# A change to a kernel

A Trainium2 kernel in raw Bass. Each change is traced through the code before it is run; then its result is given, and at the end why.

## The inputs

The reference program's inputs, by name, type and shape:

~~~text
x: float32 [2, 256, 256]
ctx_768: float32 [2, 4096, 192]
mask_BxS_bf1: bool [2, 256]
mask_BxS2_bf1: bool [2, 4096]
L0_xattn_Wq: float32 [256, 256]
L0_xattn_bq: float32 [256]
L0_xattn_Wk: float32 [192, 256]
L0_xattn_bk: float32 [256]
L0_xattn_Wv: float32 [192, 256]
L0_xattn_bv: float32 [256]
L0_xattn_Wo: float32 [256, 256]
L0_xattn_bo: float32 [256]
L0_attn_Uq: float32 [8, 32, 32]
L0_attn_Vq: float32 [8, 32, 32]
L0_attn_bq: float32 [8, 32]
L0_attn_Uk: float32 [8, 32, 32]
L0_attn_Vk: float32 [8, 32, 32]
L0_attn_bk: float32 [8, 32]
L0_attn_Uv: float32 [8, 32, 32]
L0_attn_Vv: float32 [8, 32, 32]
L0_attn_bv: float32 [8, 32]
L0_ffn_gate_w: float32 [16, 256]
L0_ffn_w1: float32 [16, 256, 128]
L0_ffn_w3: float32 [16, 256, 128]
L0_ffn_w2: float32 [16, 128, 256]
L1_xattn_Wq: float32 [256, 128]
L1_xattn_Wk: float32 [192, 128]
L1_xattn_Wv: float32 [192, 256]
L1_xattn_W_film_in: float32 [256, 512]
L1_xattn_b_film_in: float32 [512]
L1_xattn_W_film_out: float32 [256, 512]
L1_xattn_b_film_out: float32 [512]
L1_xattn_g_norm_in: float32 [256]
L1_xattn_b_norm_in: float32 [256]
L1_xattn_g_norm_out: float32 [256]
L1_xattn_b_norm_out: float32 [256]
L1_xattn_g_ffn: float32 [256]
L1_xattn_b_ffn: float32 [256]
L1_xattn_W1: float32 [256, 1024]
L1_xattn_b1: float32 [1024]
L1_xattn_W2: float32 [1024, 256]
L1_xattn_b2: float32 [256]
L1_xattn_log_dt: float32 [256]
L1_xattn_A_re: float32 [256, 64]
L1_xattn_A_im: float32 [256, 64]
L1_xattn_C_re: float32 [256, 64]
L1_xattn_C_im: float32 [256, 64]
L1_xattn_D_skip: float32 [256]
L1_xattn_mod_gate: float32 []
L1_attn_W_Q: float32 [8, 256, 32]
L1_attn_W_K: float32 [8, 256, 32]
L1_attn_W_V: float32 [8, 256, 32]
L1_attn_W_G: float32 [256, 256]
L1_attn_W_O: float32 [256, 256]
L1_attn_gn_weight: float32 [256]
L1_attn_gn_bias: float32 [256]
L1_ffn_W: float32 [32, 256, 256]
L1_ffn_b: float32 [32, 256]
L1_ffn_ids: int32 [8]
L1_ffn_weights: float32 [8]
~~~

## The kernel

This version passes the check below. Parts that the changes do not touch are left out, as marked.

~~~python
import math
import numpy as np
import concourse.bass as bass
from concourse import mybir
F32 = mybir.dt.float32
BF16 = mybir.dt.bfloat16
F32R = mybir.dt.float32r
I32 = mybir.dt.int32
U8 = mybir.dt.uint8
BYTES = {F32: 4, F32R: 4, BF16: 2, I32: 4, U8: 1}
ALU = mybir.AluOpType
ACT = mybir.ActivationFunctionType
# ... lines 13 to 17 left out
NB = 2
S = 256
T = NB * S
NT = T // P
S2 = 4096
H0, D0 = 16, 16
BLK = 512
NBB = S2 // BLK
NBLK = NB * NBB
NH = NB * H0
NCH = S2 // P
# ... lines 29 to 37 left out
    def up(self, ins, by=1):
        self.n += by
        return ins.then_inc(self.sem, by)
    def at(self, n):
        return self.sem, self.base + n
# ... lines 43 to 73 left out
def build(nc, ins, out):
    pe, act, dve, pool, sp = nc.tensor, nc.scalar, nc.vector, nc.gpsimd, nc.sync
# ... lines 76 to 83 left out
    def phase_begins(at=None):
# ... lines 85 to 108 left out
    bank = nc.alloc_psum_tensor("bank", [P, 8, 512], F32)
# ... lines 110 to 114 left out
    xn = sb("xn", [P, NT, D])
    xT = sb("xT", [P, 2, T])
# ... lines 117 to 133 left out
        ident_made.up(pool.affine_select(out=ident[:, :], in_=ident[:, :], compare_op=ALU.not_equal, fill=1.0,
                                         base=0, pattern=[[-1, P]], channel_multiplier=1))
# ... lines 136 to 161 left out
    def turn_scalar(k, banks=(0, 1)):
        for kt in range(2):
            act.wait_ge(*turned.at(2 * k + kt + 1))
            xT_made.up(act.copy(xT[:, kt, :], bank[:, banks[kt], :]))
# ... lines 166 to 179 left out
    NSTATE, LA, LB = 64, 32, 8
    W2S = 2 * NSTATE
    HALVINGS = 10
    LATER = END - 2 * S2 * 4 - 4 * 4 * DC * 4
    below = spot[0]
    spot[0] = LATER
    Bp = [sb(f"Bp{c}", [P, 4, LB, 32]) for c in "ri"]
    spot[0] = END - 2 * S2 * 4
    Ap = [sb(f"Ap{c}", [P, 4, LA, 32]) for c in "ri"]
# ... lines 189 to 239 left out
    def s4_scalar():
        for k, dst in enumerate(s4_dst):
# ... lines 242 to 244 left out
            s4T_made.up(act.copy(dst[:, :], bank[:, 7, k % 4 * P:(k % 4 + 1) * P]))
# ... lines 246 to 249 left out
    ks = [None, sb("ks1", [P, S2], F32R)]
    spot[0] = LATER + 2 * 4 * LB * 32 * 4
    qs = [sb(f"qs{j}", [P, S], F32R) for j in range(3)]
    nmax = sb("nmax", [P, 2, P], F32R)
    assert spot[0] <= END - 2 * S2 * 4
    spot[0] = END - S2 * 4
    kfirst = sb("kfirst", [P, S2], F32R)
# ... lines 257 to 285 left out
    k_parts_d = nc.dram_tensor("k_parts_d", [NB * D, 2, S2], F32).ap()
    k1_parts_d = nc.dram_tensor("k1_parts_d", [NB * P, 2, S2], F32).ap()
# ... lines 288 to 321 left out
        for name, at, n in WEIGHTS:
# ... lines 323 to 375 left out
    def keys_scalar():
# ... lines 377 to 381 left out
        def split_turned(n):
# ... lines 383 to 386 left out
            c_high.up(act.copy(ch[j][:, :], bank[:, 0, :]))
            c_high.up(act.copy(c2[j][0:DCM, :], bank[0:DCM, 1, :]))
        def copy_values(n, h):
# ... lines 390 to 393 left out
            v_copied.up(act.copy(V[:, c0:c0 + 2, :, 0:D0], bank[:, 5, :].rearrange("p (c h d) -> p c h d", c=2, h=H0)))
        def key_high(n, m):
# ... lines 396 to 400 left out
            else:
                kh_done.up(act.copy(kparts[n % 2][:, m, 0, :], bank[:, 2 + m, :]))
        act.wait_ge(*w_in_f.at(16 * 9))
        w_high.up(act.copy(w1h[:, :], wraw1[:, :]))
        w_high.up(act.copy(w2h[:, :], wraw2[:, :]))
        split_turned(0)
        act.wait_ge(*bias_in.at(32))
        for n in range(NBLK):
# ... lines 409 to 412 left out
            if n in (3, 4):
                act.wait_ge(*turned.at(n - 2))
                xT_made.up(act.copy(xT[:, n - 3, :], bank[:, 7, :]))
# ... lines 416 to 444 left out
    def keys_vector():
# ... lines 446 to 488 left out
        for n in range(NBLK):
# ... lines 490 to 504 left out
            if n == 1:
                norm_apply(xn, x)
# ... lines 507 to 512 left out
    def keys_tensor():
# ... lines 514 to 522 left out
        def turn_tokens(kt):
# ... lines 524 to 527 left out
            for i in range(NT):
                t = pe.transpose(bank[:, 7, i * P:(i + 1) * P], xn[:, i, kt * P:(kt + 1) * P], ident[:, :])
            turned.up(t)
        def queries(mt):
# ... lines 532 to 535 left out
            for kt in range(2):
                t = pe.matmul(bank[:, 7, :], wq[:, kt, mt * P:(mt + 1) * P], xT[:, kt, :], start=(kt == 0), stop=(kt == 1))
# ... lines 538 to 629 left out
    ks[0] = sb("ks0", [P, S2], F32R)
    s1, s2 = (sb(n, [P, 4, LA // 4, 32]) for n in ("s1", "s2"))
    assert spot[0] <= kparts_at + 2 * 3 * 2 * BLK * 4
    pT = sb("pT", [P, 8, 2 * S])
    sums = sb("sums", [P, NP_ - 1, P])
# ... lines 635 to 662 left out
    place = {what: at for at, what in enumerate(passing)}
    def powers_pool():
# ... lines 665 to 703 left out
        keep(Ap[0][:, :, 0, :], AR)
        keep(Ap[1][:, :, 0, :], AI)
        keep(Bp[0][:, :, 1, :], a[0][:, :])
        keep(Bp[1][:, :, 1, :], a[1][:, :])
        gps.then(pool.memset(Bp[0][:, :, 0, :], 1.0))
        gps.then(pool.memset(Bp[1][:, :, 0, :], 0.0))
# ... lines 710 to 714 left out
        def extend(pw, m, cur):
            zb = [q[:, :].rearrange("p (q a g) -> p q a g", q=4, a=1).to_broadcast([P, 4, min(m, LA // 4), 32]) for q in zz[cur]]
            for lo in range(0, m, LA // 4):
                n = min(m, LA // 4)
# ... lines 719 to 722 left out
        for m in (2, 4):
            cur = square(cur)
            extend(Bp, m, cur)
        for m in (1, 2, 4, 8, 16):
            cur = square(cur)
            extend(Ap, m, cur)
        powers_made.up(pool.tensor_scalar(Bp[1][:, :, :, :], Bp[1][:, :, :, :], -1.0, 0.0, ALU.mult, ALU.add))
# ... lines 730 to 737 left out
        at = place[p, "rows"]
# ... lines 739 to 750 left out
        at = place[p, "rows"]
# ... lines 752 to 781 left out
    def heads_tensor():
# ... lines 783 to 864 left out
        def project_batch(b):
# ... lines 866 to 869 left out
            for i in (2 * b, 2 * b + 1):
                for kt in range(2):
                    t = pe.matmul(bank[:, 3, i % 2 * D:(i % 2 + 1) * D], xT[:, kt, i * P:(i + 1) * P], wo[:, kt, :],
# ... lines 873 to 877 left out
        for p in range(NP_):
            for j in range(16):
                scores(p, j)
                for what in ahead(p, j):
                    if what[1] != "rows":
                        pass_on(*what)
                weigh_half(16 * p + j)
                for what in ahead(p, j):
                    if what[1] == "rows":
                        pass_on(*what)
# ... lines 888 to 901 left out
    def heads_scalar():
# ... lines 903 to 908 left out
        def sum_out(p):
# ... lines 910 to 912 left out
            oT_copied.up(act.copy(oT[:, :], bank[:, 7, :]))
# ... lines 914 to 921 left out
        xT_made.up(act.copy(xT[:, :, S:2 * S], bank[:, 1, :].rearrange("p (k n) -> p k n", k=2)))
    def heads_vector():
# ... lines 924 to 959 left out
        def add_batch(b):
            if b == 0:
                dve.wait_ge(*turned.at(3))
                xT_made.up(dve.tensor_copy(xT[:, :, 0:S], bank[:, 1, :].rearrange("p (k n) -> p k n", k=2)))
# ... lines 964 to 989 left out
    m8, mrow = sb("m8", [P, NB * S2 // P], U8), sb("mrow", [P, NB * S2 // P])
# ... lines 991 to 1004 left out
    mask_d = nc.dram_tensor("mask_d", [NB, S2], F32).ap()
# ... lines 1006 to 1012 left out
    def expert_high(e):
        j = e % WB
        act.wait_ge(*w_in[j].at(48 * (e // WB + 1)))
        wh_split.up(act.copy(w13p[j][:, 0, :, :, :], w13[j][:, :, :, :]))
        wh_split.up(act.copy(w2p[j][:, 0, :], w2e[j][:, :]))
# ... lines 1018 to 1082 left out
    def low_tensor():
        pe.wait_ge(*ln_made.at(4 * 2))
        turn_tensor(tokens_of(xn))
# ... lines 1086 to 1095 left out
        for m in range(2):
            pe.wait_ge(*xT_made.at(5 + m))
            for k in range(2):
                for h in range(4):
                    r = slice(h * DA, (h + 1) * DA)
                    t = pe.matmul(bank[r, 4 + 2 * m + k, :], lowW[r, k, m, :], xT[r, m, :], start=True, stop=True)
                low_up.up(t)
        for i in range(NT):
            for m in range(2):
                for h in range(4):
                    r, at = slice(h * DA, (h + 1) * DA), (2 * i + m) * DA
                    t = pe.matmul(bank[:, h, at:at + DA], xT[r, m, i * P:(i + 1) * P], lowW[r, 2, m, :],
# ... lines 1108 to 1196 left out
    def low_scalar():
# ... lines 1198 to 1200 left out
        lowW_copied.up(act.copy(lowW[:, :, :, :].rearrange("p c m d -> p (c m d)"), bank[:, 2, 0:6 * DA]))
# ... lines 1202 to 1211 left out
        vA_made.up(act.copy(vA[:, :, :, :].rearrange("p i (m h) d -> p h (i m) d", m=2),
                            bank[:, 0:4, 0:S].rearrange("p h (n d) -> p h n d", d=DA)))
        act.wait_ge(*wv_turned.at(1))
        wvT_made.up(act.copy(wvT[:, :, :].rearrange("p k c -> p (k c)"), bank[:, 5, 0:2 * DC]))
        wvT_made.up(act.copy(gwT[:, :, :].rearrange("p a b -> p (a b)"), bank[:, 5, 2 * DC:2 * DC + 2 * NE]))
        def copy_maxima(b, at):
            act.wait_ge(*mA_turned.at(b + 1))
            mT_made.up(act.copy(mT[:, b * S:(b + 1) * S], bank[:, at, 0:S]))
# ... lines 1220 to 1236 left out
        for k in range(2):
            act.wait_ge(*wvf_made.at(k + 1))
            wvf_copied.up(act.copy(wvf1[:, k, :], bank[:, 6 + k, :]))
    def low_vector():
        norm_stats(x)
        norm_apply(xn, x)
# ... lines 1243 to 1308 left out
    def moe_tensor():
        film_products(1, 4, (0,))
        pe.wait_ge(*ln_made.at(4 * 3))
        turn_tensor(tokens_of(xn))
        film_products(1, 4, (1,))
        pe.wait_ge(*xT_made.at(8))
        for i in range(NT):
            for kt in range(2):
                t = pe.matmul(bank[:, 7, i * NE:(i + 1) * NE], xT[:, kt, i * P:(i + 1) * P], gwT[:, kt, :],
                              start=(kt == 0), stop=(kt == 1))
        lg_made.up(t)
        def up(e):
            b0 = 2 * (e % 3)
            pe.wait_ge(*wh_split.at(2 * e + 1))
            pe.wait_ge(*wl_split.at(2 * e + 1))
            if e >= 3:
                pe.wait_ge(*hid_done.at(e - 2))
            for k in range(2):
                for n, (wp, xp) in enumerate(PRODUCTS):
                    for kt in range(2):
                        t = pe.matmul(bank[:, b0 + k, :], w13p[e % WB][:, wp, k, kt, :], xTp[:, xp, kt, :],
                                      start=(n == 0 and kt == 0), stop=(n == 2 and kt == 1))
            gu_made.up(t)
# ... lines 1332 to 1357 left out
    def moe_scalar():
        norm_scalar(2)
        def copy_film(k):
            act.wait_ge(*wvf_made.at(3 + k))
            wvf_copied.up(act.copy(wvf2[:, k, :], bank[0:DCM, 4 + k, :]))
        copy_film(0)
        for kt in range(2):
            act.wait_ge(*turned.at(2 * 3 + kt + 1))
            xT_made.up(act.copy(xT[:, kt, :], bank[:, kt, :]))
            xh_split.up(act.copy(xTp[:, 0, kt, :], bank[:, kt, :]))
# ... lines 1368 to 1376 left out
        def high(e):
# ... lines 1378 to 1380 left out
            hh_split.up(act.copy(hidp[e % 3][:, 0, :], hid[e % 2][:, :]))
# ... lines 1382 to 1389 left out
    def moe_vector():
        norm_vector(xn, x)
# ... lines 1392 to 1414 left out
        vec.then(dve.tensor_tensor(weight[:, :, :], prob[:, :, 0:NE], rest[:, :, 0:NE], ALU.subtract))
        for i in range(NT):
            vec.do(dve.tensor_scalar(weight[:, i, :], weight[:, i, :], den[:, i:i + 1], None, ALU.mult))
        vec.wait()
        def times_gate(e):
            dve.wait_ge(*gate_done.at(e + 1))
            if e >= 2:
                dve.wait_ge(*hh_split.at(e - 1))
            hid_done.up(dve.tensor_tensor(hid[e % 2][:, :], bank[:, 2 * (e % 3) + 1, :], gate[e % 2][:, :], ALU.mult))
        def low(e):
            dve.wait_ge(*hh_split.at(e + 1))
            hl_split.up(dve.tensor_tensor(hidp[e % 3][:, 1, :], hid[e % 2][:, :], hidp[e % 3][:, 0, :], ALU.subtract))
        def add(e):
            if e:
                dve.wait_ge(*y_added.at(NT * e))
            for i in range(NT):
                if i % 2 == 0:
                    dve.wait_ge(*y_made.at(2 * e + i // 2 + 1))
                y_added.up(dve.scalar_tensor_tensor(x[:, i, :], bank[:, 6 + i // 2, (i % 2) * D:(i % 2 + 1) * D],
                                                    weight[:, i, e:e + 1], x[:, i, :], ALU.mult, ALU.add))
        for e in range(2):
            times_gate(e)
            low(e)
        for e in range(NE):
            if e + 2 < NE:
                times_gate(e + 2)
            add(e)
            if e + 2 < NE:
                low(e + 2)
        dve.wait_ge(*y_added.at(NT * NE))
    run(moe_sync, moe_vector, moe_pool, moe_scalar, moe_tensor)
    phase_ends()
    phase_ends()
    H1, D1, KTOP = 4, 32, 32
    MASK_ROW = 3 * D1
    NROW1 = MASK_ROW + 1
    NTL, NGRP = NB * 2 * H1, NB * 2
    xkeep_d = nc.dram_tensor("xkeep_d", [2, P, NT, D], F32).ap()
    K_d = nc.dram_tensor("K_d", [S, D], F32).ap()
    film_in, tabs_in, vecs_in, ff_in, ff2_in, KT_in = (flag(n) for n in (
        "film_in", "tabs_in", "vecs_in", "ff_in", "ff2_in", "KT_in"))
    phase_begins()
    HID = 4 * D
    MT = HID // P
    NAMES = ("g_norm_out", "b_norm_out", "D_skip", "b2")
    K1s = [sb(f"K1s{h}", [P, S2], F32R) for h in range(H1)]
    ahead_top = spot[0]
    spot[0] = ahead_top - H1 * S2 * 4
    tabs = sb("tabs", [P, 4, 2, S])
    wvf1, wvf2 = sb("wvf1_", [P, 2, 2 * D]), sb("wvf2_", [DCM, 2, 2 * D])
    gb = sb("gb", [P, 2, 2 * D])
    vecs = sb("vecs", [P, len(NAMES), D])
    W1 = sb("W1", [P, 2, HID])
    xh = sb("xh", [P, NT, D])
    c0T = [sb("c0T1", [P, T]), sb("c0T2", [DCM, T])]
    W2 = sb("W2", [P, MT, D])
    xt = sb("xt", [P, NT, D])
    KT = sb("KT", [P, 2, D])
    mgate = sb("mgate", [P, 1])
    b1 = sb("b1", [P, MT])
    gcol = sb("gcol", [P, 2, 2])
    assert spot[0] <= ahead_top
    spot[0] = ahead_top
    qs1 = sb("qs1", [P, NB * H1, S], F32R)
    total = [sb("total0", [P, S2])]
    work = [sb(f"work{i}", [P, S2]) for i in range(3)]
    prepared = spot[0]
    spot[0] = prepared - S2 * 4
    xt_, xh_, norm_in = sb("xt_", [P, NT, D]), sb("xh_", [P, NT, D]), sb("norm_in", [P, 2, D])
    assert spot[0] <= prepared
    spot[0] = LATER + 2 * 4 * LB * 32 * 4
    wq1, wq3 = sb("wq1", [P, 2, P]), sb("wq3", [P, 2 * H1, 3, D1])
    assert spot[0] <= END - 2 * S2 * 4
    spot[0] = prepared
    k1_in = [[flag(f"k1_in{h}{k}") for k in range(4)] for h in range(H1)]
    wq1_in, norm_in_in, wq3_made, qone_made, q1_made, q1_high, q1_low, xh_made1, x_kept = (flag(n) for n in (
        "wq1_in", "norm_in_in", "wq3_made", "qone_made", "q1_made", "q1_high", "q1_low", "xh_made1", "x_kept"))
    def load_keys1(b, h, k):
        cols = slice(k * 1024, (k + 1) * 1024)
        r = slice(b * P + h * D1, b * P + (h + 1) * D1)
# ... lines 1495 to 1515 stand in the diff
            load_keys1(0, 0, k)
        for k, n in enumerate(("g_norm_in", "b_norm_in")):
            norm_in_in.up(sp.dma_start(norm_in[:, k, :], row("L1_xattn_" + n).to_broadcast([P, D])), 16)
        for h in range(1, H1):
            for k in range(4):
                load_keys1(0, h, k)
        sp.wait_ge(*xh_made1.at(2))
        for k, a in enumerate((xt_, xh_)):
            x_kept.up(sp.dma_start(xkeep_d[k], a[:, :, :]), 16)
    def prep_pool():
        qone_made.up(pool.memset(qs1[MASK_ROW:NROW1, :, :].bitcast(F32), 1.0))
        pool.wait_ge(*wq1_in.at(16))
        pool.wait_ge(*qone_made.at(1))
        wq3_made.up(pool.tensor_scalar(wq3[:, :, :, :], wq1[:, :, :].rearrange("p k (h a d) -> p (k h) a d", h=H1, a=1)
                                       .to_broadcast([P, 2 * H1, 3, D1]), 1.0, 0.0, ALU.mult, ALU.add))
        pool.wait_ge(*norm_in_in.at(32))
        pool.wait_ge(*wq3_made.at(1))
        pool.wait_ge(*ln_made.at(4 * 5))
        xh_made1.up(pool.tensor_tensor(xh_[:, :, :], xh_[:, :, :], norm_in[:, 0:1, :].to_broadcast([P, NT, D]), ALU.mult))
        pool.wait_ge(*xh_made1.at(1))
        xh_made1.up(pool.tensor_tensor(xh_[:, :, :], xh_[:, :, :], norm_in[:, 1:2, :].to_broadcast([P, NT, D]), ALU.add))
    def prep_tensor():
        pe.wait_ge(*ln_made.at(4 * 4))
        turn_tensor(tokens_of(xt_))
        pe.wait_ge(*wq3_made.at(1))
        pe.wait_ge(*xT_made.at(10))
    def query_product(h):
        for kt in range(2):
            t = pe.matmul(bank[0:MASK_ROW, 4 + h, :], wq3[:, kt * H1 + h, :, :].rearrange("p a d -> p (a d)"), xT[:, kt, :],
                          start=(kt == 0), stop=(kt == 1))
        q1_made.up(t)
    def query_high(h):
        act.wait_ge(*q1_made.at(h + 1))
        q1_high.up(act.activation(qs1[0:MASK_ROW, h:NB * H1:H1, :], bank[0:MASK_ROW, 4 + h, :].rearrange("p (b s) -> p b s", b=NB),
                                  ACT.Identity, scale=1.0 / math.sqrt(D1)))
    def query_low(h):
        low = slice(2 * D1, MASK_ROW)
        dve.wait_ge(*q1_high.at(h + 1))
        q1_low.up(dve.scalar_tensor_tensor(qs1[low, h:NB * H1:H1, :], bank[low, 4 + h, :].rearrange("p (b s) -> p b s", b=NB),
                                           1.0 / math.sqrt(D1), qs1[low, h:NB * H1:H1, :], ALU.mult, ALU.subtract))
    def prep_scalar():
        norm_scalar(3)
        turn_scalar(4)
        norm_scalar(4)
    def prep_vector():
        norm_vector(xt_, x)
# ... lines 1562 to 1569 stand in the diff
    LOW, FAR = -3e38, 1e30
    STEEP = 2.0 ** 66
    below = sb("below", [P, S2], BF16)
    minus = sb("minus", [P, P], BF16)
    cand = sb("cand", [P, NG, 8])
    cleft = sb("cleft", [P, NG * 8])
    top = [sb(f"top{j}", [P, KTOP]) for j in range(2)]
    count, steep = sb("count", [P, 1]), sb("steep", [P, 2])
    worst, over = sb("worst", [P, 1]), sb("over", [P, 1])
    over_i = [sb(f"over_i{j}", [1, 1], I32) for j in range(2)]
    ntop, steep_thr = sb("ntop", [P, 2]), sb("steep_thr", [P, 2])
    etop = sb("etop", [P, KTOP])
    ssum, lsum, ebias = (sb(n, [P, 2]) for n in ("ssum", "lsum", "ebias"))
    tm8 = sb("tm8", [P, NT], U8)
    tmask = sb("tmask", [P, NT])
    assert spot[0] <= LATER, spot[0] - LATER
    spot[0] = LATER
    cn = [sb(f"cn{j}", [P, 4, DC]) for j in range(NCN)]
    total += [sb(f"total{i}", [P, S2]) for i in (1, 2)]
    aT = [xT[:, j, :].rearrange("p (c q) -> p c q", c=4) for j in range(2)]
    c0 = xn[:, :, 0:DC]
    ctxn_d = ins["ctx_768"].rearrange("b (c p) d -> b p c d", p=P)
    flagged = dve.alloc_register("flagged")
    minus_made = flag("minus_made")
    cn_in = [flag(f"cn_in{j}") for j in range(NCN)]
    s_made, s_taken, sel, over_made, over_summed, over_in, exact, picked = (flag(n) for n in (
        "s_made", "s_taken", "sel", "over_made", "over_summed", "over_in", "exact", "picked"))
    lsum_made, ebias_made, added, below_made, steep_usual, e_summed = (flag(n) for n in (
        "lsum_made", "ebias_made", "added", "below_made", "steep_usual", "e_summed"))
    late_added = flag("late_added")
    total_turned, aT_made, c0_made, c0_copied, tm_in, tmask_made, c0_turned, c0T_made = (flag(n) for n in (
        "total_turned", "aT_made", "c0_made", "c0_copied", "tm_in", "tmask_made", "c0_turned", "c0T_made"))
    def home(t):
        return total[t // H1 % 3] if t % H1 == 0 else work[(3 * (t // H1) + t % H1 - 1) % 3]
    def nth_added(t):
        return 3 * (t // H1) + t % H1
    LAST = NTL - 1
    LATE = NTL - 2
    def pieces_of(s, k):
        return ([("cut", s - 2, k)] * (2 <= s <= NTL) + [("new", s + 1, k)] * (s + 1 < NTL)
                + [("cut", LAST, k - 1)] * (s == NTL and k > 0))
    order = [("new", 0, k) for k in range(4)]
    for s in range(NTL + 1):
        for k in range(4):
            order += pieces_of(s, k)
    order += [("cut", LAST, 3)]
    nth = {what: at for at, what in enumerate(order)}
    quads = {}
    for grp in range(NGRP - 1):
        first = 4 * grp + 6
        spots = [(first + j // 2, j % 2 * 2) for j in range(NQ)]
        if grp == NGRP - 2:
# ... lines 1622 to 1636 stand in the diff
            cn_in[at % NCN].up(sp.dma_start(cn[at % NCN][:, :, :],
                                            ctxn_d[at // (2 * NQ)][:, at % NQ * 4:at % NQ * 4 + 4, :]), 16)
        for at in range(NCN):
            load_context(at)
        def after_cut(t):
            sp.wait_ge(*s_made.at(nth["cut", t, 3] + 1))
        at = NCN
        for s in range(6, NTL + 1):
            if s < 6 + H1:
                for k in range(4):
                    sp.wait_ge(*s_made.at(nth["cut", s - 2, k] + 1))
                    load_keys1(1, s - 6, k)
            if s == NTL - 1:
                after_cut(LAST - 3)
                for k in range(4):
                    tabs_in.up(sp.dma_start(tabs[:, k, :, :], ins["dft"][k].rearrange("(t p) n -> p t n", p=P)), 16)
            if s == NTL:
                after_cut(LAST - 2)
                film_in.up(sp.dma_start(wvf1[:, :, :], wvf_d[0:P]), 16)
                film_in.up(sp.dma_start(wvf2[:, :, :], wvf_d[P:DC]), 16)
                for k, n in enumerate(("in", "out")):
                    film_in.up(sp.dma_start(gb[:, k, :], row("L1_xattn_b_film_" + n).to_broadcast([P, 2 * D])), 16)
                for k, n in enumerate(NAMES):
                    vecs_in.up(sp.dma_start(vecs[:, k, :], row("L1_xattn_" + n).to_broadcast([P, D])), 16)
            for k in range(4):
                if 4 * s + k in quads:
                    load_context(at)
                    at += 1
        after_cut(LAST - 1)
        sp.wait_ge(*x_kept.at(32))
        film_in.up(sp.dma_start(xh[:, :, :], xkeep_d[1]), 16)
        ff_in.up(sp.dma_start(W1[:, :, :], halves("L1_xattn_W1")), 16)
        after_cut(LAST)
        film_in.up(sp.dma_start(mgate[:, :], ins["L1_xattn_mod_gate"].rearrange("(a n) -> a n", a=1).to_broadcast([P, 1])), 16)
        sp.wait_ge(*K_stored.at(16 * 8))
        KT_in.up(sp.dma_start(KT[:, :, :], K_d.rearrange("(t p) d -> p t d", p=P)), 16)
        while at < NQ * NGRP:
            load_context(at)
            at += 1
        vecs_in.up(sp.dma_start(xt[:, :, :], xkeep_d[0]), 16)
        for k, n in enumerate(("g_ffn", "b_ffn")):
            ff_in.up(sp.dma_start(gcol[:, k, :], ins["L1_xattn_" + n].rearrange("(k p) -> p k", p=P)), 16)
        ff_in.up(sp.dma_start(b1[:, :], ins["L1_xattn_b1"].rearrange("(k p) -> p k", p=P)), 16)
        ff2_in.up(sp.dma_start(W2[:, :, :], halves("L1_xattn_W2")), 16)
    def best_tensor():
        def piece(what, t, k):
            b, qt, h = t // 8, t // H1 % 2, t % H1
            at = nth[what, t, k]
            q = slice(qt * P, (qt + 1) * P)
            b0 = 2 * (at % 3)
            if what == "new" and t < H1 and k == 0:
                pe.wait_ge(*q1_low.at(t + 1))
            if what == "new":
                pe.wait_ge(*k1_in[h][k].at(64 * (b + 1)))
            else:
                pe.wait_ge(*below_made.at(4 * t + k + 1))
            if at >= 3:
                pe.wait_ge(*s_taken.at(at - 2))
            for c in range(2):
                keys = slice((2 * k + c) * 512, (2 * k + c + 1) * 512)
                m = pe.matmul(bank[:, b0 + c, :], qs1[0:NROW1, b * H1 + h, q], K1s[h][0:NROW1, keys],
                              start=True, stop=(what == "new"))
                if what == "cut":
                    m = pe.matmul(bank[:, b0 + c, :], minus[:, :], below[:, keys], start=False, stop=True)
            s_made.up(m)
        def sum_over(t):
            pe.wait_ge(*over_made.at(t + 1))
            if t:
                pe.wait_ge(*over_in.at(t))
            pe.wait_ge(*aT_made.at(total_turned.n))
            over_summed.up(pe.matmul(bank[0:1, 6, 0:1], over[:, :], ones[:, 0:1], start=True, stop=True))
        def turn_quad(grp, n):
            at = NQ * grp + n
            if grp < NGRP - 1:
                pe.wait_ge(*added.at(4 * (3 * grp + 2) + n // 2 + 1))
            else:
                pe.wait_ge(*late_added.at(4 + n // 2 + 1))
            if at:
                pe.wait_ge(*aT_made.at(at))
            pe.wait_ge(*over_in.at(over_summed.n))
            for c in range(4):
                k0 = (4 * n + c) * P
                m = pe.transpose(bank[:, 6, c * P:(c + 1) * P], total[grp % 3][:, k0:k0 + P], ident[:, :])
            total_turned.up(m)
        def weigh_quad(grp, n):
            at = NQ * grp + n
            pe.wait_ge(*aT_made.at(at + 1))
            pe.wait_ge(*cn_in[at % NCN].at(16 * (at // NCN + 1)))
            if n == 0 and grp:
                pe.wait_ge(*c0_copied.at(grp))
            for c in range(4):
                m = pe.matmul(bank[:, 7, grp % 2 * 256:grp % 2 * 256 + DC], aT[at % 2][:, c, :], cn[at % NCN][:, c, :],
                              start=(n == 0 and c == 0), stop=(n == NQ - 1 and c == 3))
            c0_made.up(m)
        pe.wait_ge(*qone_made.at(1))
        query_product(0)
        query_product(1)
        piece("new", 0, 0)
        piece("new", 0, 1)
        query_product(2)
        pe.wait_ge(*q1_low.at(2))
        piece("new", 0, 2)
        piece("new", 0, 3)
        query_product(3)
# ... lines 1741 to 1758 stand in the diff
                turn_quad(*quads[g])
            if g + 1 in quads and g not in quads:
                turn_quad(*quads[g + 1])
        piece("cut", LAST, 3)
        for n in range(NQ):
            turn_quad(NGRP - 1, n)
            if n:
                weigh_quad(NGRP - 1, n - 1)
        weigh_quad(NGRP - 1, NQ - 1)
        for i in range(NT):
            pe.wait_ge(*c0_copied.at(i + 1))
            for k, (lo, n) in enumerate(((0, P), (P, DCM))):
                m = pe.transpose(bank[0:n, 4 + k, i * P:(i + 1) * P], c0[:, i, lo:lo + n], ident[:, :])
                if i == NT - 1:
                    c0_turned.up(m)
    def best_scalar():
        def copy_scores(t, k):
            at = nth["new", t, k]
            b0 = 2 * (at % 3)
            act.wait_ge(*s_made.at(at + 1))
            if t % H1 == 0 and t >= 3 * H1:
                act.wait_ge(*total_turned.at(NQ * (t // H1 - 2)))
            if t == 3:
                act.wait_ge(*x_kept.at(32))
            if t % H1 and nth_added(t) > 3:
                act.wait_ge(*added.at(4 * (nth_added(t) - 4) + k + 1))
            s_taken.up(act.copy(home(t)[:, k * 1024:(k + 1) * 1024], bank[:, b0:b0 + 2, :].rearrange("p c n -> p (c n)")))
        def sum_best(t):
            j = t % 2
            e_summed.up(act.activation(etop[:, :], top[j][:, :], ACT.Exp, bias=ntop[:, j:j + 1], accum_out=ssum[:, j:j + 1]))
        def log_sum(t):
            j = t % 2
            act.wait_ge(*e_summed.at(t + 1))
            lsum_made.up(act.activation(lsum[:, j:j + 1], ssum[:, j:j + 1], ACT.Ln, scale=float(H1)))
        def exp_bias(t):
            j = t % 2
            act.wait_ge(*lsum_made.at(t + 1))
            ebias_made.up(act.activation(ebias[:, j:j + 1], lsum[:, j:j + 1], ACT.Identity, bias=ntop[:, j:j + 1], scale=-1.0))
        def mark_below(t, k, n):
            act.wait_ge(*picked.at(t + 1))
            if t:
                act.wait_ge(*s_made.at(nth["cut", t - 1, k + n - 1] + 1))
            part = slice(k * 1024, (k + n) * 1024)
            below_made.up(act.activation(below[:, part], home(t)[:, part], ACT.Relu, bias=steep_thr[:, t % 2:t % 2 + 1],
                                         scale=steep[:, t % 2:t % 2 + 1]), n)
        def exps(t, k):
            at = nth["cut", t, k]
            b0 = 2 * (at % 3)
            if k == 0:
                act.wait_ge(*ebias_made.at(t + 1))
            act.wait_ge(*s_made.at(at + 1))
            s_taken.up(act.activation(home(t)[:, k * 1024:(k + 1) * 1024], bank[:, b0:b0 + 2, :].rearrange("p c n -> p (c n)"),
                                      ACT.Exp, bias=ebias[:, t % 2:t % 2 + 1]))
        def copy_quad(grp, n):
            at = NQ * grp + n
# ... lines 1814 to 1821 stand in the diff
        query_high(1)
        copy_scores(0, 0)
        copy_scores(0, 1)
        query_high(2)
        copy_scores(0, 2)
        copy_scores(0, 3)
# ... lines 1828 to 1842 stand in the diff
                    if k == 1:
                        sum_best(s - 1)
                    if k == 2:
                        log_sum(s - 1)
                    if k == 3:
                        exp_bias(s - 1)
                if s == NTL:
                    mark_below(s - 1, k, 1)
                    if k == 0:
# ... lines 1852 to 1859 stand in the diff
        for k, n in enumerate((P, DCM)):
            act.wait_ge(*c0_turned.at(k + 1))
            c0T_made.up(act.copy(c0T[k][:, :], bank[0:n, 4 + k, :]))
# ... lines 1863 to 1870 stand in the diff
            done.up(dve.max(dst, src))
            dve.wait_ge(*done.at(done.n))
            done.up(dve.match_replace(left, dst, src, LOW))
        def rounds(t):
            j = t % 2
            if t >= 2:
                dve.wait_ge(*ebias_made.at(t - 1))
            take8(top[j][:, 0:8], cand[:, :, :].rearrange("p g k -> p (g k)"), cleft[:, :], sel)
            for k in range(1, KTOP // 8 - 1):
                take8(top[j][:, 8 * k:8 * k + 8], cleft[:, :], cleft[:, :], sel)
            dve.wait_ge(*sel.at(sel.n))
            sel.up(dve.max(top[j][:, KTOP - 8:KTOP], cleft[:, :]))
            dve.tensor_reduce(worst[:, :], cand[:, :, 7], AX.X, ALU.max)
            dve.wait_ge(*sel.at(sel.n))
            sel.up(dve.tensor_scalar(cleft[:, :], cand[:, :, :].rearrange("p g k -> p (g k)"), top[j][:, KTOP - 1:KTOP], None,
                                     ALU.is_ge, ALU.add, accum_out=count[:, :]))
            dve.wait_ge(*sel.at(sel.n))
            over_made.up(dve.tensor_scalar(over[:, :], worst[:, :], top[j][:, KTOP - 1:KTOP], count[:, :], ALU.is_ge, ALU.add))
        def over_to_sbuf(t):
            dve.wait_ge(*over_summed.at(t + 1))
            over_in.up(dve.tensor_copy(over_i[t % 2][:, :], bank[0:1, 6, 0:1]))
        def settle(t):
            j = t % 2
            dve.wait_ge(*over_in.at(t + 1))
            dve.wait_ge(*steep_usual.at(max(t + 1, 2)))
            dve.reg_load(flagged, over_i[j][0:1, 0:1])
            with dve.If_ne(flagged, P * KTOP):
                exact.up(dve.match_replace(home(t)[:, :], top[j][:, 0:8], home(t)[:, :], LOW))
                for k in range(1, KTOP // 8):
                    take8(top[j][:, 8 * k:8 * k + 8], home(t)[:, :], home(t)[:, :], exact)
                exact.up(dve.memset(steep[:, j:j + 1], 1.0))
                exact.up(dve.memset(steep_thr[:, j:j + 1], FAR))
            with dve.If_eq(flagged, P * KTOP):
                dve.tensor_scalar(steep_thr[:, j:j + 1], top[j][:, KTOP - 1:KTOP], STEEP, None, ALU.mult).then_inc(exact.sem, NEX)
            dve.wait_ge(*exact.at(NEX * (t + 1)))
            picked.up(dve.tensor_scalar(ntop[:, j:j + 1], top[j][:, 0:1], -1.0, None, ALU.mult))
        def add_late(t, k):
            part = slice(k * 1024, (k + 1) * 1024)
            dve.wait_ge(*s_taken.at(nth["cut", t, k] + 1))
            if t == LATE:
                dve.wait_ge(*added.at(4 * nth_added(t - 1) - 3 + k))
            else:
                dve.wait_ge(*late_added.at(k + 1))
            late_added.up(dve.tensor_tensor(total[(NGRP - 1) % 3][:, part], total[(NGRP - 1) % 3][:, part], home(t)[:, part], ALU.add))
        def copy_c0(grp):
            dve.wait_ge(*c0_made.at(NQ * (grp + 1)))
            if grp == 0:
                dve.wait_ge(*tmask_made.at(1))
                dve.wait_ge(*K_stored.at(16 * 8))
            c0_copied.up(dve.tensor_scalar(c0[:, grp, :], bank[:, 7, grp % 2 * 256:grp % 2 * 256 + DC], tmask[:, grp:grp + 1],
                                           None, ALU.mult))
        query_low(0)
        query_low(1)
        for s in range(NTL + 1):
            for k in range(4):
                if s < NTL:
                    candidates(s, k)
                if s == 0 and k % 2:
                    query_low(2 + k // 2)
                if k == (s < NTL) and 1 <= s <= NTL:
                    over_to_sbuf(s - 1)
                    settle(s - 1)
            if s < NTL:
                rounds(s)
            if s == 1:
                dve.wait_ge(*tm_in.at(16))
                tmask_made.up(dve.tensor_copy(tmask[:, :], tm8[:, :]))
            if s >= 9 and (s - 9) % H1 == 0:
                copy_c0((s - 9) // H1)
        for t in (LATE, LAST):
            for k in range(4):
                add_late(t, k)
                if (t, k) == (LAST, 0):
                    copy_c0(NGRP - 2)
        copy_c0(NGRP - 1)
    def best_pool():
        for j in range(2):
            steep_usual.up(pool.memset(steep[:, j:j + 1], -STEEP))
        for t in range(LATE):
            pool.wait_ge(*below_made.at(4 * (t + 1)))
            steep_usual.up(pool.memset(steep[:, t % 2:t % 2 + 1], -STEEP))
            if t % H1 == 0:
                continue
            acc = total[t // H1 % 3]
            for k in range(4):
# ... lines 1956 to 1959 left out
                added.up(pool.tensor_tensor(acc[:, part], acc[:, part], home(t)[:, part], ALU.add))
# ... lines 1961 to 2032 left out
    def film_tensor():
# ... lines 2034 to 2079 left out
        def up(m):
            if m >= 2:
                pe.wait_ge(*ffh_made.at(m - 1))
            for kt in range(2):
                t = pe.matmul(bank[:, 2 + m % 2, :], W1g[:, kt, m * P:(m + 1) * P], xT[:, kt, :], start=(kt == 0), stop=(kt == 1))
            ff_up.up(t)
# ... lines 2086 to 2094 left out
    def film_scalar():
        for c in range(2):
            act.wait_ge(*Kf_made.at(c + 1))
            Kf_copied.up(act.copy(Kf[:, c, :, :].rearrange("p f d -> p (f d)"), bank[:, c, :]))
# ... lines 2099 to 2213 left out
    def ret_tensor():
# ... lines 2215 to 2219 left out
        turn_tensor(tokens_of(xn))
        pe.wait_ge(*xT_made.at(14))
        pe.wait_ge(*wmT_made.at(2))
        for k, (c, m) in enumerate(ROTATED):
            for kt in range(2):
                t = pe.matmul(bank[:, 2 + k, :], wr_[c][:, kt, m * P:(m + 1) * P], xT[:, kt, :], start=(kt == 0), stop=(kt == 1))
            rot_made.up(t)
        def project_pair(c, b, done):
            for i in (2 * b, 2 * b + 1):
                for kt in range(2):
                    t = pe.matmul(bank[:, 6 + b, i % 2 * D:(i % 2 + 1) * D], xT[:, kt, i * P:(i + 1) * P], wr_[c][:, kt, :],
# ... lines 2231 to 2267 left out
        def project_batch(w, b, done):
            for i in (2 * b, 2 * b + 1):
                for kt in range(2):
                    t = pe.matmul(bank[:, 4 + i, 0:D], xT[:, kt, i * P:(i + 1) * P], w[:, kt, :], start=(kt == 0), stop=(kt == 1))
# ... lines 2272 to 2295 left out
        for b in range(NB):
            pe.wait_ge(*n_made.at(2 * b + 2))
            turn_batch(tokens_of(xn), b, 2 + b, xn_turned)
            pe.wait_ge(*xnT_made.at(b + 1))
            project_batch(wmT, b, a_made)
    def ret_scalar():
        for kt in range(2):
            act.wait_ge(*mix_turned.at(kt + 1))
            wmT_made.up(act.copy(wmT[:, kt, :], bank[:, 4 + kt, 0:D]))
# ... lines 2305 to 2307 left out
        for b in range(NB):
            act.wait_ge(*v_made.at(b + 1))
            v_copied.up(act.copy(vr[:, 2 * b:2 * b + 2, :].rearrange("p t d -> p (t d)"), bank[:, 6 + b, :]))
# ... lines 2311 to 2313 left out
        def copy_turned(n):
# ... lines 2315 to 2317 left out
            yT_copied.up(act.copy(yT[n % 2][:, :], bank[:, 4 + n % 2, 0:S]))
# ... lines 2319 to 2324 left out
        def copy_batch(b, from_bank, turned_, done):
            act.wait_ge(*turned_.at(b + 1))
            done.up(act.copy(xT[:, :, b * S:(b + 1) * S], bank[:, from_bank, :].rearrange("p (k n) -> p k n", k=2)))
# ... lines 2328 to 2344 left out
    def ret_vector():
        norm_vector(xn, x)
# ... lines 2347 to 2382 left out
        for b in range(NB):
# ... lines 2384 to 2397 left out
            for i in tiles:
                vec.do(dve.tensor_scalar(xn[:, i, :], x[:, i, :], mv[:, i, 0:1], rstd[:, i:i + 1], ALU.subtract, ALU.mult), n_made)
# ... lines 2400 to 2428 left out
~~~

## The check

Each version is built for the chip and then run in the instruction-level simulator with its race detector on. The run must end, and the outputs must be finite and agree with the reference within bounds. A version can fail by a data race, a semaphore race, a deadlock, NaN or inf, wrong values, a read of memory that it has not written, or a refusal by the build. The simulator fills memory that was never written with NaN and refuses most reads of bytes that still belong to an earlier tile.

## Change 1, to the kernel above

~~~diff
--- before.py
+++ after.py
@@ -1495,21 +1495,22 @@
         for s, part in enumerate((0, 1, 0)):
             k1_in[h][k].up(sp.dma_start(K1s[h][s * D1:(s + 1) * D1, cols].bitcast(F32), k1_parts_d[r, part, cols]), 16)
         k1_in[h][k].up(sp.dma_start(K1s[h][MASK_ROW:NROW1, cols].bitcast(F32), mask_d[b:b + 1, cols]), 16)
-    kst = [a.rearrange("p i d -> p (i d)").rearrange("p (a g) -> p a g", a=LA) for a in (xn[:, :, :], xT[:, :, :])]
+    kst = xn[:, 0:2, :].rearrange("p i d -> p (i d)").rearrange("p (t b g) -> p t b g", t=2, b=LB)
     K_made, K_copied, K_stored = flag("K_made"), flag("K_copied"), flag("K_stored")
     def kernel_sixteenth(at, k_bank):
         for i in range(4 * at, 4 * at + 4):
             hs, g = slice(i // 32 * NSTATE, (i // 32 + 1) * NSTATE), i % 32
             for c in range(2):
                 for q in range(4):
-                    m = pe.matmul(bank[32 * q:32 * q + LB, k_bank, i % 16 * LA:(i % 16 + 1) * LA],
-                                  Bp[c][hs, q, :, g], Ap[c][hs, q, :, g], start=(c == 0), stop=(c == 1))
-        if at % 4 == 3:
+                    m = pe.matmul(bank[32 * q:32 * q + LA, k_bank, i * LB:(i + 1) * LB],
+                                  Ap[c][hs, q, :, g], Bp[c][hs, q, :, g], start=(c == 0), stop=(c == 1))
+        if at == 15:
             K_made.up(m)
-    def copy_kernel(n, k_bank):
-        act.wait_ge(*K_made.at(n + 1))
-        K_copied.up(act.copy(kst[n // 2][:, :, n % 2 * 16:n % 2 * 16 + 16].rearrange("p a g -> p g a"),
-                             bank[:, k_bank, :].rearrange("p (g a) -> p g a", a=LA)))
+    def copy_kernel(k_bank):
+        act.wait_ge(*K_made.at(1))
+        for t in range(2):
+            K_copied.up(act.copy(kst[:, t, :, :].rearrange("p b g -> p g b"),
+                                 bank[:, k_bank, 256 * t:256 * (t + 1)].rearrange("p (g b) -> p g b", b=LB)))
     def prep_sync():
         wq1_in.up(sp.dma_start(wq1[:, :, :], halves("L1_xattn_Wq")), 16)
         for k in range(4):
@@ -1562,8 +1563,8 @@
         vec.wait()
         norm_vector(xh_, xt_)
     run(prep_sync, prep_pool, prep_vector, prep_scalar, prep_tensor)
-    GC = 128
-    NG = S2 // GC
+    NG, NGQ = 40, 10
+    edge = [g // NGQ * 1024 + g % NGQ * 1024 // NGQ for g in range(NG)] + [S2]
     NQ = 8
     NEX = 9
     NCN = 4
@@ -1622,15 +1623,16 @@
             spots = [(first, 0), (first, 2)] + [(first + 1, k) for k in range(4)] + [(first + 2, k) for k in range(2)]
         for n, (s, k) in enumerate(spots):
             quads[4 * s + k] = (grp, n)
-    K_BANK, K_TURN = 7, 5
+    K_BANK, MINUS_TURN, K_LAST = 7, 5, 11
+    sixteenths = (1, 1, 1, 1, 2, 2, 2, 2, 1, 1, 1, 1)
     def best_sync():
         tm_in.up(sp.dma_start(tm8[:, :], ins["mask_BxS_bf1"].rearrange("b (t p) -> p (b t)", p=P)), 16)
         for t in range(2):
-            sp.wait_ge(*K_copied.at(2 * t + 2))
+            sp.wait_ge(*K_copied.at(t + 1))
             for q in range(4):
                 at = t * P + q * 32
-                K_stored.up(sp.dma_start(K_d.rearrange("(a b) d -> b a d", b=LB)[:, :, at:at + 32],
-                                         kst[t][32 * q:32 * q + LB, :, :]), 16)
+                K_stored.up(sp.dma_start(K_d.rearrange("(a b) d -> a b d", b=LB)[:, :, at:at + 32],
+                                         kst[32 * q:32 * q + LA, t, :, :]), 16)
         def load_context(at):
             if at >= NCN:
                 sp.wait_ge(*c0_made.at(at - NCN + 1))
@@ -1741,18 +1743,25 @@
         pe.wait_ge(*powers_made.at(1))
         for g in range(4 * (NTL + 1)):
             s, k = g // 4, g % 4
+            if g == 2 * 4:
+                pe.wait_ge(*minus_made.at(1))
+            if g == K_LAST + 1:
+                pe.wait_ge(*K_copied.at(2))
+            sums_now = s > 0 and k == (s < NTL)
             for what in pieces_of(s, k):
+                if sums_now and what[0] == "new":
+                    if s == 1:
+                        pe.wait_ge(*q1_low.at(H1))
+                    sum_over(s - 1)
+                    sums_now = False
                 piece(*what)
-            if s and k == (s < NTL):
-                if s == 1:
+            if sums_now:
+                sum_over(s - 1)
+            if g <= K_LAST:
+                if g == 0:
                     pe.wait_ge(*q1_low.at(H1))
-                sum_over(s - 1)
-            if g == K_TURN:
-                for n in range(16):
-                    if n and n % 4 == 0:
-                        pe.wait_ge(*K_copied.at(n // 4))
+                for n in range(sum(sixteenths[:g]), sum(sixteenths[:g + 1])):
                     kernel_sixteenth(n, K_BANK)
-                pe.wait_ge(*minus_made.at(1))
             if g - 1 in quads:
                 weigh_quad(*quads[g - 1])
             if g in quads and g - 1 in quads:
@@ -1814,8 +1823,6 @@
             act.wait_ge(*total_turned.at(at + 1))
             if at >= 2:
                 act.wait_ge(*c0_made.at(at - 1))
-            else:
-                act.wait_ge(*K_stored.at(16 * 8))
             aT_made.up(act.copy(xT[:, at % 2, :], bank[:, 6, :]))
         act.preload_act_table_set("natural_log_exp_and_others")
         query_high(0)
@@ -1828,15 +1835,17 @@
         query_high(3)
         for s in range(NTL + 1):
             for k in range(4):
+                if 4 * s + k in quads:
+                    copy_quad(*quads[4 * s + k])
                 for what, t, piece in pieces_of(s, k):
                     if what == "new":
                         copy_scores(t, piece)
                     else:
                         exps(t, piece)
-                if 4 * s + k == K_TURN:
+                if 4 * s + k == MINUS_TURN:
                     minus_made.up(act.activation(minus[:, :], identb[:, :], ACT.Identity, scale=-1.0))
-                    for quarter in range(4):
-                        copy_kernel(quarter, K_BANK)
+                if 4 * s + k == K_LAST:
+                    copy_kernel(K_BANK)
                 if 1 <= s < NTL:
                     if k % 2:
                         mark_below(s - 1, k - 1, 2)
@@ -1852,8 +1861,6 @@
                         sum_best(s - 1)
                         log_sum(s - 1)
                         exp_bias(s - 1)
-                if 4 * s + k in quads:
-                    copy_quad(*quads[4 * s + k])
         exps(LAST, 3)
         for n in range(NQ):
             copy_quad(NGRP - 1, n)
@@ -1863,8 +1870,8 @@
     def best_vector():
         def candidates(t, k):
             dve.wait_ge(*s_taken.at(nth["new", t, k] + 1))
-            for g in range(8 * k, 8 * k + 8):
-                m = dve.max(cand[:, g, :], home(t)[:, g * GC:(g + 1) * GC])
+            for g in range(NGQ * k, NGQ * (k + 1)):
+                m = dve.max(cand[:, g, :], home(t)[:, edge[g]:edge[g + 1]])
             sel.up(m)
         def take8(dst, src, left, done):
             dve.wait_ge(*done.at(done.n))
~~~

### Trace

1. The diff, hunk by hunk.
- Hunk 1: `kst` becomes one view of `xn[:, 0:2, :]`, shape [P, 2, 8, 32]. `kernel_sixteenth` swaps operands (`Ap` stationary, `Bp` moving) and writes bank `k_bank` at partitions 32q..32q+32, columns i*8. `K_made` rises once. `copy_kernel` makes two copies after one wait.
- Hunk 2: `NG` goes from 32 to 40, with uneven `edge` boundaries; `cand` and `cleft` grow.
- Hunk 3: `K_LAST = 11`, `sixteenths`; the `K_d` stores wait `K_copied` at t+1 and read 32 partitions.
- Hunk 4: TensorE gets the `minus_made` wait at g=8, a `K_copied` wait at g=12, `sum_over` ahead of the "new" piece, and the sixteenths spread over g=0..11.
- Hunk 5: `copy_quad` loses its `K_stored` wait.
- Hunks 6, 7: `copy_quad` moves to the head of the turn; `copy_kernel` runs at turn 11.
- Hunk 8: `candidates` takes 10 groups per 1024 columns.

2. Shapes and legality of the new matmul. `HID = 4 * D` and the bank slices of `D` per half give D = 256, so `xn[:, 0:2, :]` holds 512 values = 2·8·32. `Ap[c][hs, q, :, g]` is [64, 32], `Bp[c][hs, q, :, g]` is [64, 8]; the output is [32, 8] at partition 32q, columns 8i..8i+8 for i = 0..63, which ends at 512, one bank. `sixteenths` sums to 16, so n runs 0..15. Operands start at partition 0 or 64, outputs at 0/32/64/96: legal tile positions.

3. Accumulation bits. For each i, the four c=0 matmuls have `start` and each covers its own quadrant; the c=1 matmuls add before the next i starts. The next start clears bits only, and finished columns are not added to again. The data stays.

4. Layout into `K_d`. Bank element: partition 32q+a, column 256t + 8g + b, with t = i//32. The copy puts it at `kst[32q+a, t, b, g]`. The store writes `K_d` row 8a+b, column 128t+32q+g, from `kst[32q:32q+32, t]`, shape [32, 8, 32] on both sides. The old version placed Bp[b]·Ap[a] at the same row 8a+b and column. Values agree. All 128 partitions and 512 columns of bank 7 are written before `K_made.at(1)`.

5. Do two row tiles write bank 7 together? `hs` is rows 0..63 for i < 32 and rows 64..127 for i ≥ 32. In the old code the bank held 16 values of i, and `pe.wait_ge(*K_copied.at(n // 4))` stood before n = 8, so i=31 and i=32 were separated by a wait on a copy that itself waited for `K_made` on the i=31 matmul. That loop and its waits are removed. The Trainium skill, "PSUM — Partial Sum Buffer", states that different row tiles may not access one bank at the same time, that software must synchronise them, and that such a pair raises the collision error. The question is what now lies between n=7 and n=8.

6. The split by turn. Prefix sums of `sixteenths`: g=0..3 give n=0..3, g=4 gives 4,5, g=5 gives 6,7, g=6 gives 8,9, g=7 gives 10,11, g=8..11 give 12..15. The boundary falls between g=5 and g=6. Between them TensorE runs `pieces_of(1, 2)` = ("new", 2, 2): `nth` is 10, banks 2 and 3. Its waits are `k1_in[2][2].at(64)` and `s_taken.at(8)`. The eighth `s_taken` is `copy_scores(1, 3)` of turn 3, which follows `s_made` of a piece issued before n=3. Neither wait depends on the n=7 matmuls. No matmul of n=4..7 carries an increment; the next is `s_made` on piece 10, and nothing on TensorE waits for it or for `s_taken.at(11)` before n=8 (that wait comes with piece 13). So no semaphore orders the last rows-0..63 write against the first rows-64..127 write, same bank, same four quadrants.

7. What stands between them in hardware terms? Two matmuls of piece 10 over `qs1[0:NROW1]`, 97 rows, to other banks. The Trainium skill, "TensorE: Matmul & The Clock Gate", states that matmuls start and end in program order, and that tiles of different row groups overlap. The intervening matmuls use the rows of both halves, which makes a real overlap unlikely on the chip, but in-order start and end is not a completion fence: the page states no guarantee that i=31 has finished writing when i=32 starts. The pair stays without synchronisation.

8. Bank 7's other users. `query_product(3)` writes it, `query_high(3)` and `query_low(3)` read it; `pe.wait_ge(*q1_low.at(H1))` at g=0 precedes n=0, and `query_low(3)` waits `q1_high.at(4)`. `weigh_quad` first runs at g=25, after `K_copied.at(2)` at g=12. Deadlock at g=0? `query_low(3)` follows `candidates(0, 3)`, which needs `s_taken.at(4)`, from pieces issued earlier; ScalarE's `query_high(3)` needs only `q1_made.at(4)`. No cycle. At g=12, ScalarE's turn 11 needs `K_made`, raised at g=11, and pieces up to turn 11. Closed.

9. Removed `K_stored` wait in `copy_quad`. It guarded `xT` while it served as `kst[1]`. `kst` now lies only in `xn`, which `copy_c0` overwrites after `dve.wait_ge(*K_stored.at(16 * 8))`; eight stores still give 128. The last `xT` readers, the query products, are covered by `total_turned` on later matmuls.

10. Sync queue. It now blocks until turn 11 before the context loads and batch-1 keys; these are needed from g=25 and g=28. Of the keys, turn 11 needs only those of batch 0, issued in `prep_sync`.

11. `minus`. Made at turn 5, first read by ("cut", 0, 0) at g=8, where the wait now stands.

12. `sum_over(s - 1)` moved. At g=5 it precedes piece ("new", 2, 1). `over_made.at(1)` comes from `rounds(0)`, independent of it. `over_to_sbuf(s-1)` follows `candidates(s, 1)`, fed in turn s-1. For s = 15 and 16 no "new" piece exists and the trailing `if sums_now` runs it. Its `aT_made.at(total_turned.n)` wait: at g=25, one quad is turned (at g=23), and ScalarE copies it at the head of turn 24. For group 2, the turn at g=60 for spot 61 is copied at the head of turn 61, before ScalarE waits on that turn's pieces; this needs the moved `copy_quad`, and it is there. Its `c0_made.at(at - 1)` comes from a weigh issued a turn or more earlier.

13. `edge`: 0, 102, 204, 307, …, 921, 1024; group 39 ends at 4096. Each k stays in its 1024 columns. `count` and the test `P * KTOP` do not depend on NG. `cand` and `cleft` grow by 256 bytes each; the total against `LATER` depends on lines left out.

14. Weighing. Values, counts and wait chains hold. One fault remains: rows 0..63 and rows 64..127 write bank 7 with the former wait removed and only unrelated matmuls between. It is structural, present on every schedule, met at g=6. A pass needs the intervening full-height matmuls to count as ordering; a refusal over the 512 bytes ranks lower. The forecast is a PSUM bank conflict.

Verdict before the run: it fails with a data race (chance of passing: 42 in 100).

### Result

The version failed with a data race.

~~~text
PsumBankConflict: PSUM bank conflict (core 0): PE WRITE(bank) and the earlier PE WRITE(bank) both use PSUM bank 7, partitions 0-31, and nothing orders them: the earlier instruction is PE instruction #4349 and engine PE is only synchronized with PE instructions through #4187. PSUM collision: two Tensor Engine matmuls from different row tiles (stationary operands at SBUF partitions 0 and 64, tiling mode 64x32) write the same PSUM bank quadrant (partitions 0-31 and 0-31) without ordering. The PE array runs different row tiles of one tiling mode concurrently; on trn2 this is NRT error 1004 (PSUM_COLLISION) at 4 or more fp32 columns per matmul and silently wrong sums at 1-2 columns.
Prior Instruction I-13269 :  PE Matmult out=[dt.float32@bank_set+3832:[[4096, 32], [1, 8]]] in=[dt.float32@Bpi_69_set+31:[[1024, 64], [32, 8]], dt.float32@Api_71_set+31:[[4096, 64], [32, 32]]] start_tensor_calc=False stop_tensor_calc=True tile_size=(64, 32) tile_position=(0, 0) 
Current Instruction I-13277 :  PE Matmult out=[dt.float32@bank_set+3840:[[4096, 32], [1, 8]]] in=[dt.float32@Bpr_68_set+65536:[[1024, 64], [32, 8]], dt.float32@Apr_70_set+262144:[[4096, 64], [32, 32]]] start_tensor_calc=True stop_tensor_calc=False tile_size=(64, 32) tile_position=(64, 0) 
~~~

## Trying a fix

Steps 5 to 7 found this: the earlier write, I-13269 (PE #4349, offset 3832, so `i` = 31), is not covered by synchronization through #4187 when I-13277 (offset 3840, `i` = 32) writes the same quadrant of bank 7 from row tile 64. A wait on the 31st product's completion is needed before `n` = 8.

~~~diff
--- before.py
+++ after.py
@@ -1505,8 +1505,8 @@
                     m = pe.matmul(bank[32 * q:32 * q + LA, k_bank, i * LB:(i + 1) * LB],
                                   Ap[c][hs, q, :, g], Bp[c][hs, q, :, g], start=(c == 0), stop=(c == 1))
-        if at == 15:
+        if at in (7, 15):
             K_made.up(m)
     def copy_kernel(k_bank):
-        act.wait_ge(*K_made.at(1))
+        act.wait_ge(*K_made.at(2))
         for t in range(2):
             K_copied.up(act.copy(kst[:, t, :, :].rearrange("p b g -> p g b"),
@@ -1762,4 +1762,6 @@
                     pe.wait_ge(*q1_low.at(H1))
                 for n in range(sum(sixteenths[:g]), sum(sixteenths[:g + 1])):
+                    if n == 8:
+                        pe.wait_ge(*K_made.at(1))
                     kernel_sixteenth(n, K_BANK)
             if g - 1 in quads:
~~~

`K_made` now rises on the last matmul of n = 7, and TensorE waits for it before n = 8, so every write from rows 0..63 has ended before rows 64..127 begin. The copies wait for the count 2, hence for both halves. The awaited matmul is issued earlier on the same queue, so no cycle arises. The main risk is a second fault in the moved `sum_over` or `copy_quad`, which this stop at g = 6 hid. Chance of passing: 83 in 100.

The patched version passed the check.

The pass bears out the cause and the forecast that no cycle arises, in the simulator; the patched version was not run on a chip. In the try's cause, "the 31st product's" is wrong: `i` = 31 is the 32nd value of `i`. The patch cures the fault and keeps the change. The wait could also stand at the head of g = 6.

## Why change 1 failed

The rule is the one in the message: matmuls from different row tiles of one tiling mode may not write one bank and quadrant together, and software must synchronise them. Before the change, `pe.wait_ge(*K_copied.at(n // 4))` before n = 8 ordered this boundary.

A real overlap at 8 columns would give error 1004; whether the two 97-row matmuls in between prevent it on a chip is unsettled and not run.

The trace in hindsight. Steps 5 and 6 decided it: the removed wait, the boundary between g = 5 and g = 6, and `s_taken.at(8)` all recount correctly.

Step 12 is false in "the turn at g=60 for spot 61". At g = 60 neither turn condition holds, since 60 is in `quads` and 59 is not. Spot 61 is turned at g = 61, after `sum_over(14)`, whose `aT_made` wait reaches only the copy of spot 60, turned at g = 59. ScalarE makes that copy in turn 60 at either place, so the step's claim that this wait needs the moved `copy_quad` falls too.

The runs settle step 14's doubts: the checker does not count the intervening matmuls as ordering, and the 512 added bytes, which step 13 left on unprinted lines, were not refused. The patched version passed with the moved `sum_over` and `copy_quad` in place, so no second fault showed. Step 7's "unlikely on the chip" remains a guess.

To carry over. When matmuls from different row tiles of one tiling mode (operands that start at different SBUF partitions, here 0 and 64) write one PSUM bank and quadrant, find each index where the row tile changes and check that TensorE has, before the later tile's first matmul, an explicit drain or a wait on a semaphore that shows the earlier tile's last matmul has ended. List what each removed TensorE wait used to separate.
